# A change to a kernel

A Trainium2 kernel in raw Bass. Each change is traced through the code before it is run; then its result is given, and at the end why.

## The inputs

From the reference program:

~~~python
kernel_name = 'mk_gnn_resnorm_d1_gnn_r8_727a1e'
~~~

The reference program's inputs, by name, type and shape:

~~~text
x: float32 [12500, 128]
src: int32 [212500]
dst: int32 [212500]
edge_attr_16: float32 [212500, 16]
L0_gnn_ee_w1: float32 [16, 128]
L0_gnn_ee_b1: float32 [128]
L0_gnn_ee_g1: float32 [128]
L0_gnn_ee_bb1: float32 [128]
L0_gnn_ee_w2: float32 [128, 128]
L0_gnn_ee_b2: float32 [128]
L0_gnn_mlp_w1: float32 [128, 128]
L0_gnn_mlp_b1: float32 [128]
L0_gnn_mlp_g1: float32 [128]
L0_gnn_mlp_bb1: float32 [128]
L0_gnn_mlp_w2: float32 [128, 128]
L0_gnn_mlp_b2: float32 [128]
L0_gnn_mlp_g2: float32 [128]
L0_gnn_mlp_bb2: float32 [128]
~~~

## The kernel

This version passes the check below. Parts that the changes do not touch are left out, as marked.

~~~python
from contextlib import ExitStack
import numpy as np
import concourse.bass as bass
from concourse import mybir
F32, F32R, I32, BF16 = mybir.dt.float32, mybir.dt.float32r, mybir.dt.int32, mybir.dt.bfloat16
ALU = mybir.AluOpType
ACT = mybir.ActivationFunctionType
AX_X = mybir.AxisListType.X
P = 128
N, E, D, ED = 12500, 212500, 128, 16
EPS = 1e-5
GROUP_TILES = 8
# ... lines 13 to 19 stand in the diff
PAIR = 2
PARTS = 4
BODY = 4
BODIES = GROUPS // BODY
GROUP_COLS = GROUP_EDGES // PAIR
GRAM_COLS, GRAM_SLOTS = 1024, 4
GRAM_LOADS = TILES * ED // GRAM_COLS
GRAM_BODIES = GRAM_LOADS // GRAM_SLOTS
GRAM_REST = GRAM_LOADS % GRAM_SLOTS
CHUNK = 512
CHUNKS = N // CHUNK
# ... lines 31 to 45 stand in the diff
            return ctx.enter_context(nc.sbuf_tensor(name, shape, dt))
        def sem(name):
            return ctx.enter_context(nc.semaphore(name))
        table = sb("table", [P, 2, NT])
        rows = sb("rows", [P, 4, GROUP_TILES * D])
        onehot = sb("onehot", [P, 2, GROUP_TILES, WINDOW])
# ... lines 52 to 54 left out
        dst_i = sb("dst_i", [P, TILES], I32)
        dst_f = sb("dst_f", [P, TILES])
        rel = sb("rel", [P, TILES])
        idx = sb("idx", [P, 2, 2 * GROUP_TILES], I32)
        iota = sb("iota_sb", [P, WINDOW])
        ident = sb("ident_sb", [P, P])
# ... lines 61 to 68 stand in the diff
        ee_w1high = sb("ee_w1high", [P, PAIR * D], F32R)
        ee_w1parts = sb("ee_w1parts", [P, PAIR * D], F32R)
        ee_shift = sb("ee_shift", [P, D])
        ee_negshift = sb("ee_negshift", [P, D])
        shift_col = sb("shift_col", [P, 1])
        per_edge = sb("per_edge", [P, 1])
        low_rows = sb("low_rows_sb", [P, 2])
        ee_w1 = sb("ee_w1_sb", [ED, D])
        ee_w2 = sb("ee_w2_sb", [D, D])
        mlp_w1 = sb("mlp_w1_sb", [D, D])
        mlp_w2 = sb("mlp_w2_sb", [D, D])
# ... lines 80 to 83 left out
        stage_o = sb("stage_o", [P, 2, CHUNK])
# ... lines 85 to 91 left out
        cov1 = sb("cov1", [ED, ED])
        prod = sb("prod", [ED, 2, D])
        bnrow = sb("bnrow", [P, 5, D])
        base_min = sb("base_min", [BASE_ROWS, 2])
        base0 = sb("base0", [P, GROUPS])
        base = sb("base", [P, GROUPS])
        base_i = sb("base_i", [1, GROUPS], I32)
        wide = sb("wide", [P, 4])
        rounds_i = sb("rounds_i", [1, 1], I32)
        bn_parts = sb("bn_parts", [P, CHUNKS + 1, 6])
# ... lines 102 to 111 stand in the diff
        weights_in, dst_in, groups_in, base_out, base_in = (
            sem(n) for n in ("weights_in", "dst_in", "groups_in", "base_out", "base_in"))
# ... lines 114 to 127 stand in the diff
                def reload(s, i):
                    sp.wait_ge(gram_done, i * GRAM_SLOTS + (s + 1 - GRAM_SLOTS))
                    sp.wait_ge(gram_summed, i * GRAM_SLOTS + (s + 1 - GRAM_SLOTS))
# ... lines 131 to 136 stand in the diff
                for s in range(GRAM_REST):
                    reload(s, GRAM_BODIES)
            @block.scalar
            def _(act):
                for t, n in ((ident, "ident"), (iota, "iota"), (block_mask, "block_mask"), (fold, "fold"),
                             (ee_w1bd, "ee_w1bd"), (low_rows, "low_rows"), (ee_w1, "ee_w1"), (ee_w2, "ee_w2"),
                             (mlp_w1, "mlp_w1"), (mlp_w2, "mlp_w2")):
                    act.dma_start(t[:], a[n]).then_inc(weights_in, 16)
                for k, n in enumerate(("ee_b1", "ee_g1", "ee_bb1")):
                    act.dma_start(rowvec[:, k, :], a[n].rearrange("(o d) -> o d", o=1).broadcast_to([P, D])
                                  ).then_inc(weights_in, 16)
                for k, n in enumerate(("ee_b2", "mlp_b1", "mlp_g1", "mlp_bb1", "mlp_b2", "mlp_g2", "mlp_bb2")):
                    act.dma_start(colvec[:, k:k + 1], a[n].rearrange("(d o) -> d o", o=1)).then_inc(weights_in, 16)
                act.wait_ge(base_ready, 1)
                act.dma_start(base_dram.rearrange("(r two) -> r two", two=2), base_min[:]).then_inc(base_out, 16)
# ... lines 152 to 169 stand in the diff
                    pe.wait_ge(gram_in[s], 16 * (i + 1))
                    for b in range(GRAM_COLS // P):
                        x = rows[:, s, b * P:(b + 1) * P]
                        mm = pe.matmul(ps[:, 0, 0:P], x, x, start=(n == 0 and b == 0), stop=True,
                                       skip_group_check=True)
                    mm.then_inc(gram_done, 1)
                for s in range(GRAM_SLOTS):
                    gram_slot(s, s, 0)
                with pe.Fori(1, GRAM_BODIES) as i:
                    for s in range(GRAM_SLOTS):
# ... lines 180 to 204 stand in the diff
                steps = [0]
                def link(ins):
                    steps[0] += 1
                    ins.then_inc(step, 1)
                    dve.wait_ge(step, steps[0])
                dve.wait_ge(groups_in, 16)
                dve.tensor_reduce(base_min[:], table[0:BASE_ROWS, 1, 0:2 * GROUP_EDGES].bitcast(I32)
# ... lines 212 to 226 stand in the diff
                                      rows[:, s, 0:GRAM_COLS].rearrange("p (n c) -> p c n", c=ED),
                                      AX_X, ALU.add).then_inc(gram_summed, 1)
                with dve.Fori(0, GRAM_BODIES) as i:
                    for s in range(GRAM_SLOTS):
                        sum_slot(s, i)
# ... lines 232 to 237 stand in the diff
                link(dve.tensor_tensor(gram[:], ps[:, 0, 0:P], block_mask[:], ALU.mult))
                dve.wait_ge(pe_step, 1)
                link(dve.tensor_scalar(mean_row[:], ps[0:1, 1, 0:ED], 1.0 / E, None, ALU.mult))
                link(dve.tensor_scalar(mean_col[:], ps[0:ED, 2, 0:1], 1.0 / E, None, ALU.mult))
                link(dve.tensor_copy(gram1[:], ps[:, 3, 0:ED]))
                dve.wait_ge(pe_step, 2)
                link(dve.tensor_scalar(cov1[:], ps[0:ED, 4, 0:ED], 1.0 / E, None, ALU.mult))
                link(dve.tensor_tensor(cov[:], cov1[:], ps[0:ED, 5, 0:ED], ALU.subtract))
                dve.wait_ge(pe_step, 3)
# ... lines 247 to 254 stand in the diff
                link(dve.tensor_tensor(bnrow[:, 4, :], bnrow[:, 3, :], bnrow[:, 1, :], ALU.mult))
                link(dve.tensor_tensor(ee_shift[:], bnrow[:, 4, :], rowvec[:, 2, :], ALU.add))
                dve.tensor_scalar(ee_negshift[:], ee_shift[:], -1.0, None, ALU.mult)
                link(dve.tensor_tensor(ee_w1f[:].rearrange("r (q d) -> r q d", q=PAIR),
                                       ee_w1bd[:].rearrange("r (q d) -> r q d", q=PAIR),
                                       bnrow[:, 1:2, :].broadcast_to([P, PAIR, D]), ALU.mult))
                link(dve.tensor_scalar(ee_w1high[:], ee_w1f[:], low_rows[:, 1:2], None, ALU.mult))
                dve.tensor_tensor(ee_w1parts[:], ee_w1f[:], ee_w1high[:].bitcast(F32), ALU.subtract)
                dve.wait_ge(pe_step, 5)
                link(dve.tensor_copy(shift_col[:], ps[:, 0, 0:1]))
                dve.wait_ge(pe_step, 6)
                link(dve.tensor_tensor(per_edge[:], ps[:, 1, 0:1], colvec[:, 0:1], ALU.add))
# ... lines 267 to 272 stand in the diff
        idx_in = [sem("idx_in0"), sem("idx_in1")]
# ... lines 274 to 284 stand in the diff
                def _(pool):
                    for s in round_sems:
                        pool.sem_clear(s)
                @block.vector
                def _(dve):
                    dve.tensor_tensor(rel[:].rearrange("p (g t) -> p g t", t=GROUP_TILES),
                                      dst_f[:].rearrange("p (g t) -> p g t", t=GROUP_TILES),
                                      base[:].unsqueeze(2).broadcast_to([P, GROUPS, GROUP_TILES]), ALU.subtract)
                    dve.tensor_copy(base_i[:], base[0:1, :])
        def window_sums(dve, kinds):
            def make_onehot(g, u):
                wait(dve, sums_done, g - 1)
                dve.tensor_tensor(onehot[:, u % 2],
                                  iota[:].unsqueeze(1).broadcast_to([P, GROUP_TILES, WINDOW]),
                                  rel[:, bass.ds(g * GROUP_TILES, GROUP_TILES)].unsqueeze(2)
                                  .broadcast_to([P, GROUP_TILES, WINDOW]), ALU.is_equal).then_inc(onehot_done, 1)
            def clamp(g, u):
                dve.wait_ge(features_done, g + 1)
                wait(dve, sums_done, g - 1)
# ... lines 304 to 308 left out
            def add_window(g, u):
                at = dve.value_load(base_i[0:1, bass.ds(g, 1)], min_val=0, max_val=NT - WINDOW)
                dve.wait_ge(sums_done, g + 1)
                wait(dve, added, g)
# ... lines 313 to 315 left out
            def body(i, last=False):
                for u in range(BODY):
                    if not (last and u == BODY - 1):
                        make_onehot(i * BODY + u + 1, u + 1)
                        if kinds == 2:
                            clamp(i * BODY + u + 1, u + 1)
                    add_window(i * BODY + u, u)
            make_onehot(0, 0)
            if kinds == 2:
                clamp(0, 0)
            body(0)
            with dve.Fori(1, BODIES - 1) as i:
# ... lines 328 to 334 stand in the diff
            open_round()
            with nc.Block() as block:
                @block.sync
                def _(sp):
                    def load(i, s):
                        for part in range(PARTS):
                            sp.dma_start(ea[part * PAIR * ED:(part + 1) * PAIR * ED, s, :],
                                         a["edges_t"][:, bass.ds((i * 2 + s) * 2 * GROUP_COLS, 2 * GROUP_COLS)]
                                         ).then_inc(ea_in[s], 16)
                    load(0, 0)
                    load(0, 1)
                    with sp.Fori(1, BODIES) as i:
                        for s in range(2):
                            sp.wait_ge(parts_done, i * BODY + (2 * s - 2))
                            load(i, s)
                @block.scalar
                def _(act):
                    def high(i, u):
                        if u % 2 == 0:
                            act.wait_ge(ea_in[u // 2], 16 * PARTS * (i + 1))
                        wait(act, parts_done, i * BODY + (u - 1))
                        act.activation(ea_high[:, u % 2, :], ea[:, u // 2, (u % 2) * GROUP_COLS:(u % 2 + 1) * GROUP_COLS],
                                       ACT.Copy, scale=low_rows[:, 0:1]).then_inc(high_done, 1)
                    for u in range(BODY):
                        high(0, u)
                    with act.Fori(1, BODIES) as i:
                        for u in range(BODY):
                            high(i, u)
                @block.gpsimd
                def _(pool):
                    def split(i, u):
                        wait(pool, features_done, i * BODY + (u - 1))
                        pool.wait_ge(high_done, i * BODY + u + 1)
                        pool.tensor_tensor(ea_parts[:, u % 2, :],
                                           ea[:, u // 2, (u % 2) * GROUP_COLS:(u % 2 + 1) * GROUP_COLS],
                                           ea_high[:, u % 2, :].bitcast(F32), ALU.subtract).then_inc(parts_done, 1)
                    for u in range(BODY):
                        split(0, u)
                    with pool.Fori(1, BODIES) as i:
                        for u in range(BODY):
                            split(i, u)
                @block.tensor
                def _(pe):
                    def features(g, u):
                        wait(pe, clamped, g - 1)
# ... lines 380 to 385 left out
                    def sums(g, u):
                        wait(pe, added, g - 1)
# ... lines 388 to 408 left out
                @block.vector
                def _(dve):
                    window_sums(dve, kinds=2)
        x_in, h_out = [sem("x_in0"), sem("x_in1")], [sem("h_out0"), sem("h_out1")]
        projected, h_half, h_ready, h_kept, turned, h_copied = (
            sem(n) for n in ("projected", "h_half", "h_ready", "h_kept", "turned", "h_copied"))
        def over_chunks(engine, step_of, slots=2):
            for s in range(slots):
                step_of(s, s, CHUNK)
            with engine.Fori(1, CHUNKS // slots) as i:
# ... lines 419 to 424 stand in the diff
            for k in range(PER):
                tr = pe.transpose(ps[0:n // PER, bank, k * D:(k + 1) * D], source[:, k:n:PER], ident[:])
            return tr
        def rows_of(dram, c, n):
            return dram[bass.ds(c * CHUNK, n), :].rearrange("(p k) d -> p (k d)", k=PER)
        with nc.Block() as block:
            @block.sync
            def _(sp):
# ... lines 433 to 447 stand in the diff
                    wait(pe, h_half, c - 1)
                    pe.matmul(ps[:, s, 0:n], ee_w2[:], table[:, 0, bass.ds(c * CHUNK, n)], start=True, stop=True
                              ).then_inc(projected, 1)
                    if not (isinstance(c, int) and c == 0):
                        turn_h(c - 1, 1 - s, CHUNK)
                def turn_h(c, s, n):
                    pe.wait_ge(h_ready, c + 1)
                    wait(pe, h_copied, c - 1)
                    turn(pe, 2 + s, stage_h[:, s, :], n).then_inc(turned, 1)
                over_chunks(pe, project)
                turn_h(CHUNKS, 0, TAIL)
            @block.vector
            def _(dve):
                def combine(c, s, n):
                    dve.wait_ge(projected, c + 1)
                    wait(dve, turned, c - 1)
                    wait(dve, h_kept, c - 1)
                    dve.scalar_tensor_tensor(stage_h[:, s, 0:n], table[:, 1, bass.ds(c * CHUNK, n)], per_edge[:, 0:1],
                                             ps[:, s, 0:n], ALU.mult, ALU.add).then_inc(h_half, 1)
                    dve.wait_ge(x_in[s], uses(c, s) + 16)
                    dve.wait_ge(h_half, c + 1)
# ... lines 469 to 474 stand in the diff
                    act.wait_ge(h_ready, c + 1)
                    act.copy(table[:, 0, bass.ds(c * CHUNK, n)], stage_h[:, s, 0:n]).then_inc(h_kept, 1)
                    act.wait_ge(turned, c + 1)
# ... lines 478 to 484 stand in the diff
                @block.sync
                def _(sp):
                    def load(i, s):
                        sp.dma_start(idx[:, s, :], a["src_tiles"][:, bass.ds((i * 2 + s) * 2 * GROUP_TILES,
                                                                             2 * GROUP_TILES)]).then_inc(idx_in[s], 16)
                    load(0, 0)
                    load(0, 1)
                    with sp.Fori(1, BODIES) as i:
                        for s in range(2):
                            sp.wait_ge(gathered[2 * s], i * (16 * GROUP_TILES))
                            sp.wait_ge(gathered[2 * s + 1], i * (16 * GROUP_TILES))
                            load(i, s)
                @block.gpsimd
                def _(pool):
                    def body(i):
                        for u in range(BODY):
                            if u % 2 == 0:
                                pool.wait_ge(idx_in[u // 2], 16 * (i + 1))
                            wait(pool, sums_done, i * BODY + (u - 3))
# ... lines 504 to 514 left out
                def _(pe):
                    def body(i):
                        for u in range(BODY):
                            g = i * BODY + u
                            wait(pe, added, g - 1)
                            pe.wait_ge(onehot_done, g + 1)
                            pe.wait_ge(gathered[u], (i + 1) * (16 * GROUP_TILES))
                            for t in range(GROUP_TILES):
                                mm = pe.matmul(ps[:, 4 + 2 * (u % 2), 0:WINDOW], rows[:, u, t * D:(t + 1) * D],
                                               onehot[:, u % 2, t, :], start=(t == 0), stop=(t == GROUP_TILES - 1))
                            mm.then_inc(sums_done, 1)
                    body(0)
                    with pe.Fori(1, BODIES) as i:
                        body(i)
                @block.vector
                def _(dve):
                    window_sums(dve, kinds=1)
        made, kept, stats, ready, bn_root = ([sem(f"{n}{k}") for k in range(2)]
                                    for n in ("made", "kept", "stats", "bn_ready", "bn_root"))
        relued = sem("relued")
        z, y1, y2 = table[:, 0], table[:, 1], table[:, 0]
        for layer in range(2):
# ... lines 537 to 547 stand in the diff
                        wait(pe, kept[layer], c - 3)
                        if layer:
                            pe.wait_ge(relued, c + 1)
                        moving = stage_h[:, s % 2, 0:n] if layer else source[:, bass.ds(c * CHUNK, n)]
                        pe.matmul(ps[:, s, 0:n], weight[:], moving, start=True, stop=True).then_inc(made[layer], 1)
                    over_chunks(pe, dense, slots=4)
                @block.scalar
                def _(act, layer=layer, bias=bias, source=source, out=out):
                    def relu(c, s, n):
                        wait(act, made[1], c - 1)
                        act.activation(stage_h[:, s % 2, 0:n], source[:, bass.ds(c * CHUNK, n)], ACT.Relu,
                                       bias=bn_col[:, 0, 3:4], scale=bn_col[:, 0, 1:2]).then_inc(relued, 1)
                    def keep(c, s, n):
                        act.wait_ge(made[layer], c + 1)
                        act.activation(out[:, bass.ds(c * CHUNK, n)], ps[:, s, 0:n], ACT.Identity,
                                       bias=colvec[:, bias:bias + 1]).then_inc(kept[layer], 1)
                    def relu_and_keep(c, s, n):
                        relu(c, s, n)
                        if not (isinstance(c, int) and c == 0):
                            keep(c - 1, (s - 1) % 4, CHUNK)
                    if layer:
                        over_chunks(act, relu_and_keep, slots=4)
# ... lines 570 to 575 stand in the diff
                        dve.wait_ge(kept[layer], c + 1)
                        dve.bn_stats(bn_parts[:, bass.ds(c, 1), :].rearrange("p o s -> p (o s)"),
                                     out[:, bass.ds(c * CHUNK, n)]).then_inc(stats[layer], 1)
                    over_chunks(dve, measure)
                    dve.wait_ge(stats[layer], CHUNKS + 1)
                    k = [0]
                    def link(ins):
                        k[0] += 1
# ... lines 584 to 590 stand in the diff
                                           bn_col[:, layer, 1:2], ALU.mult))
                    link(dve.tensor_tensor(bn_col[:, layer, 3:4], colvec[:, bias + 2:bias + 3],
                                           bn_col[:, layer, 2:3], ALU.subtract))
        xr_in, out_done = [sem("xr_in0"), sem("xr_in1")], [sem("out0"), sem("out1")]
# ... lines 595 to 614 stand in the diff
                def load(c, s, n):
                    wait(sp, residual, c - 1)
                    sp.dma_start(stage_x[:, s % 2, 0:n], a["x_t"][:, bass.ds(c * CHUNK, n)]).then_inc(xr_in[s % 2], 16)
# ... lines 618 to 624 stand in the diff
            def _(pool):
                def add_x(c, s, n):
                    pool.wait_ge(relu2, c + 1)
                    pool.wait_ge(xr_in[s % 2], uses(c, s % 2) + 16)
                    wait(pool, turned2, c - 1)
                    pool.tensor_tensor(summed[:, s % 2, 0:n], stage_h[:, s % 2, 0:n], stage_x[:, s % 2, 0:n], ALU.add
                                       ).then_inc(residual, 1)
                over_chunks(pool, add_x, slots=SLOTS)
            @block.tensor
# ... lines 634 to 640 stand in the diff
            def _(dve):
                def measure(c, s, n):
                    q = n // PER
                    dve.wait_ge(turned2, c + 1)
                    for k in range(PER):
                        ins = dve.bn_stats(ln_parts[0:q, s, k, :], ps[0:q, s, k * D:(k + 1) * D])
                    ins.then_inc(ln_stat, 1)
                def invert(c, s, n):
                    q = n // PER
                    dve.wait_ge(rooted, c + 1)
                    dve.reciprocal(ln_rstd[0:q, s, 0, :], ln_root[0:q, s, :]).then_inc(ln_inverse, 1)
# ... lines 652 to 659 stand in the diff
                def shift(c, s, n):
                    q = n // PER
                    dve.wait_ge(ln_inverse, c + 1)
                    dve.scalar_tensor_tensor(ln_rstd[0:q, s, 1, :], ln_out[0:q, s, :, 0], -1.0, ln_rstd[0:q, s, 0, :],
                                             ALU.mult, ALU.mult).then_inc(ln_ready, 1)
# ... lines 665 to 674 stand in the diff
            @block.scalar
            def _(act):
                def relu(c, s, n):
                    wait(act, residual, c - 1)
                    act.activation(stage_h[:, s % 2, 0:n], y2[:, bass.ds(c * CHUNK, n)], ACT.Relu,
                                   bias=bn_col[:, 1, 3:4], scale=bn_col[:, 1, 1:2]).then_inc(relu2, 1)
# ... lines 681 to 687 stand in the diff
                    act.wait_ge(ln_ready, c + 1)
                    wait(act, out_done[s % 2], uses(c, s % 2))
                    for k in range(PER):
                        ins = act.activation(stage_o[0:q, s % 2, k * D:(k + 1) * D], ps[0:q, s, k * D:(k + 1) * D],
# ... lines 692 to 698 stand in the diff
    import concourse.bacc as bacc
    from concourse.bass_utils import run_bass_kernel_spmd
    def laid(v):
        return np.ascontiguousarray(v)
    padded = TILES * P
# ... lines 704 to 706 left out
    dst_p = np.full(padded, NO_NODE, dst.dtype)
# ... lines 708 to 742 left out
~~~

## The check

Each version is built for the chip and then run in the instruction-level simulator with its race detector on. The run must end, and the outputs must be finite and agree with the reference within bounds. A version can fail by a data race, a semaphore race, a deadlock, NaN or inf, wrong values, a read of memory that it has not written, or a refusal by the build. The simulator fills memory that was never written with NaN and refuses most reads of bytes that still belong to an earlier tile.

## Change 1, to the kernel above

~~~diff
--- before.py
+++ after.py
@@ -13,7 +13,7 @@
 GROUP_EDGES = GROUP_TILES * P
 GROUPS = -(-E // GROUP_EDGES)
 TILES = GROUPS * GROUP_TILES
-WINDOW = 96
+WINDOW = 80
 ROUNDS_ALL = -(-N // WINDOW)
 NT = ROUNDS_ALL * WINDOW + WINDOW
 NO_NODE = 1 << 20
@@ -31,15 +31,11 @@
 TAIL = N - CHUNKS * CHUNK
 PER = 4
 BASE_ROWS = GROUPS // 2
-assert GROUPS % BODY == 0 and TILES * ED % GRAM_COLS == 0 and CHUNKS % 4 == 0 and TAIL % PER == 0
+assert GROUPS % BODY == 0 and TILES * ED % GRAM_COLS == 0 and CHUNKS % 12 == 0 and TAIL % PER == 0
 def wait(engine, semaphore, value):
     if isinstance(value, int) and value <= 0:
         return
     engine.wait_ge(semaphore, value)
-def inverse_root(pool, out, variance, eps, minus_half, semaphore, value):
-    pool.tensor_tensor(out, variance, eps, ALU.add).then_inc(semaphore, 1)
-    pool.wait_ge(semaphore, value)
-    pool.tensor_tensor(out, out, minus_half, ALU.pow).then_inc(semaphore, 1)
 def build(nc, a):
     with ExitStack() as ctx:
         def sb(name, shape, dt=F32):
@@ -61,8 +57,7 @@
         block_mask = sb("block_mask_sb", [P, P])
         fold = sb("fold_sb", [P, ED])
         ones = sb("ones", [P, P])
-        minus_half = sb("minus_half", [P, D])
-        eps = sb("eps", [P, D])
+        eps = sb("eps", [P, 1])
         ones_bf = sb("ones_bf", [P, P], BF16)
         ee_w1bd = sb("ee_w1bd_sb", [P, PAIR * D])
         ee_w1f = sb("ee_w1f", [P, PAIR * D])
@@ -102,10 +97,10 @@
         bn_out = sb("bn_out", [P, 2, 2])
         bn_col = sb("bn_col", [P, 2, 4])
         summed = sb("summed", [P, 2, CHUNK])
-        ln_parts = sb("ln_parts", [P, 4, PER, 6])
-        ln_out = sb("ln_out", [P, 4, PER, 2])
-        ln_root = sb("ln_root", [P, 4, PER])
-        ln_rstd = sb("ln_rstd", [P, 4, 2, PER])
+        ln_parts = sb("ln_parts", [P, 6, PER, 6])
+        ln_out = sb("ln_out", [P, 6, PER, 2])
+        ln_root = sb("ln_root", [P, 6, PER])
+        ln_rstd = sb("ln_rstd", [P, 6, 2, PER])
         ps = ctx.enter_context(nc.psum_tensor("ps", [P, 8, 512], F32))
         base_dram = nc.dram_tensor("base_scratch", (GROUPS,), F32, kind="Internal").ap()
         h_dram = nc.dram_tensor("h_scratch", (N, D), F32, kind="Internal").ap()
@@ -114,14 +109,13 @@
         gram_in = [sem(f"gram_in{s}") for s in range(GRAM_SLOTS)]
         gram_summed, gram_done = sem("gram_summed"), sem("gram_done")
         base_ready, step, pe_step, cleared = sem("base_ready"), sem("step"), sem("pe_step"), sem("cleared")
-        root_ready = sem("root_ready")
+        root_ready, checked = sem("root_ready"), sem("checked")
         WEIGHTS = 13 + 7
+        def rewind(dve):
+            dve.tensor_scalar(base[:], base0[:], wide[:, 2:3], None, ALU.mult)
         with nc.Block() as block:
             @block.sync
             def _(sp):
-                sp.dma_start(table[0:BASE_ROWS, 1, 0:2 * GROUP_EDGES].bitcast(I32),
-                             a["dst_groups"].rearrange("(r two) e -> r (two e)", two=2)).then_inc(groups_in, 16)
-                sp.dma_start(dst_i[:], a["dst_tiles"]).then_inc(dst_in, 16)
                 def load(s, n):
                     sp.dma_start(rows[:, s, 0:GRAM_COLS],
                                  a["edges"][:, bass.ds(n * GRAM_COLS, GRAM_COLS)]).then_inc(gram_in[s], 16)
@@ -131,6 +125,9 @@
                     load(s, i * GRAM_SLOTS + s)
                 for s in range(GRAM_SLOTS):
                     load(s, s)
+                sp.dma_start(table[0:BASE_ROWS, 1, 0:2 * GROUP_EDGES].bitcast(I32),
+                             a["dst_groups"].rearrange("(r two) e -> r (two e)", two=2)).then_inc(groups_in, 16)
+                sp.dma_start(dst_i[:], a["dst_tiles"]).then_inc(dst_in, 16)
                 with sp.Fori(1, GRAM_BODIES) as i:
                     for s in range(GRAM_SLOTS):
                         reload(s, i)
@@ -152,18 +149,29 @@
                 act.wait_ge(base_out, 16)
                 act.dma_start(base0[:], base_dram.rearrange("(o g) -> o g", o=1).broadcast_to([P, GROUPS])
                               ).then_inc(base_in, 16)
+                act.wait_ge(cleared, 1)
+                act.wait_ge(pe_step, 4)
+                act.activation(bnrow[:, 2, :], ps[:, 7, 0:D], ACT.Sqrt, bias=eps[:]).then_inc(root_ready, 1)
             @block.gpsimd
             def _(pool):
+                pool.memset(eps[:], EPS).then_inc(cleared, 1)
                 pool.memset(ones[:], 1.0).then_inc(cleared, 1)
                 pool.memset(ones_bf[:], 1.0).then_inc(cleared, 1)
-                pool.memset(minus_half[:], -0.5).then_inc(cleared, 1)
-                pool.memset(eps[:], EPS).then_inc(cleared, 1)
                 pool.memset(table[:, 0, :], 0.0).then_inc(cleared, 1)
                 pool.wait_ge(base_ready, 1)
                 pool.memset(table[:, 1, :], 0.0).then_inc(cleared, 1)
-                pool.wait_ge(step, 14)
-                pool.wait_ge(cleared, 4)
-                inverse_root(pool, bnrow[:, 0, :], bnrow[:, 2, :], eps[:], minus_half[:], root_ready, 1)
+                pool.wait_ge(base_in, 16)
+                pool.wait_ge(base_ready, 2)
+                grouped = rel[:].rearrange("p (g t) -> p g t", t=GROUP_TILES)
+                pool.tensor_tensor(grouped, dst_f[:].rearrange("p (g t) -> p g t", t=GROUP_TILES),
+                                   base0[:].unsqueeze(2).broadcast_to([P, GROUPS, GROUP_TILES]), ALU.subtract
+                                   ).then_inc(checked, 1)
+                pool.wait_ge(checked, 1)
+                pool.tensor_scalar(dst_i[:].bitcast(F32), rel[:], NO_NODE / 2.0, None, ALU.is_lt).then_inc(checked, 1)
+                pool.wait_ge(checked, 2)
+                pool.tensor_scalar(rel[:], rel[:], float(WINDOW), None, ALU.is_ge).then_inc(checked, 1)
+                pool.wait_ge(checked, 3)
+                pool.tensor_tensor(rel[:], rel[:], dst_i[:].bitcast(F32), ALU.mult).then_inc(checked, 1)
             @block.tensor
             def _(pe):
                 def gram_slot(n, s, i):
@@ -180,25 +188,25 @@
                         gram_slot(None, s, i)
                 for s in range(GRAM_REST):
                     gram_slot(None, s, GRAM_BODIES)
-                pe.wait_ge(cleared, 1)
-                pe.wait_ge(step, 6)
+                pe.wait_ge(cleared, 2)
+                pe.wait_ge(step, 2)
                 pe.wait_ge(weights_in, 16 * WEIGHTS)
                 pe.matmul(ps[0:1, 1, 0:ED], ones[:, 0:1], part1[:], start=True, stop=True)
                 pe.matmul(ps[0:ED, 2, 0:1], part1[:], ones[:, 0:1], start=True, stop=True)
                 pe.matmul(ps[:, 2, 8:9], ones[:], wide[:, 0:1], start=True, stop=True)
                 pe.matmul(ps[:, 3, 0:ED], gram[:], fold[:], start=True, stop=True).then_inc(pe_step, 1)
-                pe.wait_ge(step, 9)
+                pe.wait_ge(step, 5)
                 pe.matmul(ps[0:ED, 4, 0:ED], fold[:], gram1[:], start=True, stop=True)
                 pe.matmul(ps[0:ED, 5, 0:ED], mean_row[:], mean_row[:], start=True, stop=True).then_inc(pe_step, 1)
-                pe.wait_ge(step, 11)
+                pe.wait_ge(step, 7)
                 pe.matmul(ps[0:ED, 6, 0:D], cov[:], ee_w1[:], start=True, stop=True).then_inc(pe_step, 1)
-                pe.wait_ge(step, 13)
+                pe.wait_ge(step, 9)
                 pe.matmul(ps[:, 7, 0:D], ones[0:ED, :], prod[:, 0, :], start=True, stop=True)
                 pe.matmul(ps[:, 7, D:2 * D], ones[0:ED, :], prod[:, 1, :], start=True, stop=True
                           ).then_inc(pe_step, 1)
-                pe.wait_ge(step, 19)
+                pe.wait_ge(step, 15)
                 pe.matmul(ps[:, 0, 0:1], ee_shift[0:1, :], ones[0:1, 0:1], start=True, stop=True).then_inc(pe_step, 1)
-                pe.wait_ge(step, 22)
+                pe.wait_ge(step, 18)
                 pe.matmul(ps[:, 1, 0:1], ee_w2[:], shift_col[:], start=True, stop=True).then_inc(pe_step, 1)
             @block.vector
             def _(dve):
@@ -212,15 +220,6 @@
                                   .rearrange("r (two e) -> r two e", two=2), AX_X, ALU.min).then_inc(base_ready, 1)
                 dve.wait_ge(dst_in, 16)
                 dve.tensor_copy(dst_f[:], dst_i[:]).then_inc(base_ready, 1)
-                dve.wait_ge(base_in, 16)
-                dve.wait_ge(base_ready, 2)
-                link(dve.tensor_tensor(rel[:].rearrange("p (g t) -> p g t", t=GROUP_TILES),
-                                       dst_f[:].rearrange("p (g t) -> p g t", t=GROUP_TILES),
-                                       base0[:].unsqueeze(2).broadcast_to([P, GROUPS, GROUP_TILES]), ALU.subtract))
-                link(dve.tensor_scalar(dst_i[:].bitcast(F32), rel[:], NO_NODE / 2.0, None, ALU.is_lt))
-                link(dve.scalar_tensor_tensor(rel[:], rel[:], float(WINDOW), dst_i[:].bitcast(F32),
-                                              ALU.is_ge, ALU.mult))
-                link(dve.tensor_reduce(wide[:, 0:1], rel[:], AX_X, ALU.max))
                 def sum_slot(s, i):
                     dve.wait_ge(gram_in[s], 16 * (i + 1))
                     dve.tensor_reduce(part[:, bass.ds(i * GRAM_SLOTS + s, 1), :],
@@ -232,6 +231,8 @@
                 for s in range(GRAM_REST):
                     sum_slot(s, GRAM_BODIES)
                 dve.wait_ge(gram_summed, GRAM_LOADS)
+                dve.wait_ge(checked, 4)
+                dve.tensor_reduce(wide[:, 0:1], rel[:], AX_X, ALU.max)
                 link(dve.tensor_reduce(part1[:], part[:].rearrange("p n c -> p c n"), AX_X, ALU.add))
                 dve.wait_ge(gram_done, GRAM_LOADS)
                 dve.wait_ge(weights_in, 16 * WEIGHTS)
@@ -247,8 +248,8 @@
                 link(dve.tensor_tensor(prod[:, 0, :], ps[0:ED, 6, 0:D], ee_w1[:], ALU.mult))
                 link(dve.tensor_scalar(prod[:, 1, :], ee_w1[:], mean_col[:, 0:1], None, ALU.mult))
                 dve.wait_ge(pe_step, 4)
-                link(dve.tensor_copy(bnrow[:, 2, :], ps[:, 7, 0:D]))
-                dve.wait_ge(root_ready, 2)
+                dve.wait_ge(root_ready, 1)
+                link(dve.reciprocal(bnrow[:, 0, :], bnrow[:, 2, :]))
                 link(dve.tensor_tensor(bnrow[:, 1, :], bnrow[:, 0, :], rowvec[:, 1, :], ALU.mult))
                 link(dve.tensor_tensor(bnrow[:, 2, :], ps[:, 7, D:2 * D], rowvec[:, 0, :], ALU.add))
                 link(dve.tensor_tensor(bnrow[:, 3, :], rowvec[:, 0, :], bnrow[:, 2, :], ALU.subtract))
@@ -267,6 +268,7 @@
                 link(dve.tensor_scalar(wide[:, 1:2], ps[:, 2, 8:9], 0.5, None, ALU.is_ge))
                 link(dve.tensor_scalar(wide[:, 2:3], wide[:, 1:2], -1.0, 1.0, ALU.mult, ALU.add))
                 link(dve.tensor_scalar(rounds_i[:], wide[0:1, 1:2], float(ROUNDS_ALL - 1), 1.0, ALU.mult, ALU.add))
+                rewind(dve)
         ea_in = [sem("ea_in0"), sem("ea_in1")]
         high_done, parts_done, features_done, clamped, onehot_done, sums_done, added = (
             sem(n) for n in ("high_done", "parts_done", "features_done", "clamped", "onehot_done", "sums_done", "added"))
@@ -274,11 +276,6 @@
         gathering = sem("gathering")
         gathered = [sem(f"gathered{s}") for s in range(4)]
         round_sems = [*ea_in, high_done, parts_done, features_done, clamped, onehot_done, sums_done, added, *idx_in, gathering, *gathered]
-        def rewind():
-            with nc.Block() as block:
-                @block.vector
-                def _(dve):
-                    dve.tensor_scalar(base[:], base0[:], wide[:, 2:3], None, ALU.mult)
         def open_round():
             with nc.Block() as block:
                 @block.gpsimd
@@ -328,7 +325,6 @@
                 body(i)
             body(BODIES - 1, last=True)
             dve.tensor_scalar(base[:], base[:], float(WINDOW), None, ALU.add)
-        rewind()
         nc.all_engine_barrier()
         rounds = nc.values_load(rounds_i[0:1, 0:1], min_val=1, max_val=ROUNDS_ALL)
         with nc.Fori(0, rounds):
@@ -419,6 +415,19 @@
                 for s in range(slots):
                     step_of(i * slots + s, s, CHUNK)
             step_of(CHUNKS, CHUNKS % slots, TAIL)
+        def between(c, s, n):
+            pass
+        def lagging(engine, stages, slots):
+            def step_of(c, s, n):
+                for k, stage in enumerate(stages):
+                    if isinstance(c, int) and c < k:
+                        break
+                    stage(c - k, (s - k) % slots, n if k == 0 else CHUNK)
+            over_chunks(engine, step_of, slots=slots)
+            for late in range(1, len(stages)):
+                for k in range(late, len(stages)):
+                    c = CHUNKS + late - k
+                    stages[k](c, c % slots, TAIL if c == CHUNKS else CHUNK)
         def uses(c, s):
             return (c // 2) * 16 if isinstance(c, int) else (c - s) * 8
         def turn(pe, bank, source, n):
@@ -433,15 +442,12 @@
                 def load(c, s, n):
                     wait(sp, h_ready, c - 1)
                     sp.dma_start(stage_x[:, s, 0:n], a["x_t"][:, bass.ds(c * CHUNK, n)]).then_inc(x_in[s], 16)
-                over_chunks(sp, load)
-            @block.gpsimd
-            def _(pool):
                 def store(c, s, n):
-                    pool.wait_ge(h_copied, c + 1)
-                    pool.dma_start(rows_of(h_dram, c, n), stage_o[0:n // PER, s, :]).then_inc(h_out[s], 16)
-                over_chunks(pool, store)
-                pool.wait_ge(h_out[0], 16 * (CHUNKS // 2 + 1))
-                pool.wait_ge(h_out[1], 16 * (CHUNKS // 2))
+                    sp.wait_ge(h_copied, c + 1)
+                    sp.dma_start(rows_of(h_dram, c, n), stage_o[0:n // PER, s, :]).then_inc(h_out[s], 16)
+                lagging(sp, [load, between, store], slots=2)
+                sp.wait_ge(h_out[0], 16 * (CHUNKS // 2 + 1))
+                sp.wait_ge(h_out[1], 16 * (CHUNKS // 2))
             @block.tensor
             def _(pe):
                 def project(c, s, n):
@@ -469,6 +475,7 @@
                     dve.tensor_tensor(stage_h[:, s, 0:n], stage_h[:, s, 0:n], stage_x[:, s, 0:n], ALU.add
                                       ).then_inc(h_ready, 1)
                 over_chunks(dve, combine)
+                rewind(dve)
             @block.scalar
             def _(act):
                 def keep(c, s, n):
@@ -478,7 +485,6 @@
                     wait(act, h_out[s], uses(c, s))
                     act.copy(stage_o[0:n // PER, s, :], ps[0:n // PER, 2 + s, :]).then_inc(h_copied, 1)
                 over_chunks(act, keep)
-        rewind()
         with nc.Fori(0, rounds):
             open_round()
             with nc.Block() as block:
@@ -537,11 +543,6 @@
             weight, bias = (mlp_w1, 1) if layer == 0 else (mlp_w2, 4)
             source, out = (z, y1) if layer == 0 else (y1, y2)
             with nc.Block() as block:
-                @block.gpsimd
-                def _(pool, layer=layer):
-                    pool.wait_ge(ready[layer], 1)
-                    inverse_root(pool, bn_col[:, layer, 0:1], bn_out[:, layer, 1:2], eps[:, 0:1], minus_half[:, 0:1],
-                                 bn_root[layer], 1)
                 @block.tensor
                 def _(pe, layer=layer, weight=weight, source=source):
                     def dense(c, s, n):
@@ -570,6 +571,9 @@
                         keep(CHUNKS, CHUNKS % 4, TAIL)
                     else:
                         over_chunks(act, keep, slots=4)
+                    act.wait_ge(ready[layer], 1)
+                    act.activation(bn_col[:, layer, 2:3], bn_out[:, layer, 1:2], ACT.Sqrt, bias=eps[:]
+                                   ).then_inc(bn_root[layer], 1)
                 @block.vector
                 def _(dve, layer=layer, bias=bias, out=out):
                     def measure(c, s, n):
@@ -584,7 +588,8 @@
                         ins.then_inc(ready[layer], 1)
                         dve.wait_ge(ready[layer], k[0])
                     link(dve.bn_aggr(bn_out[:, layer, :], bn_parts[:]))
-                    dve.wait_ge(bn_root[layer], 2)
+                    dve.wait_ge(bn_root[layer], 1)
+                    link(dve.reciprocal(bn_col[:, layer, 0:1], bn_col[:, layer, 2:3]))
                     link(dve.tensor_tensor(bn_col[:, layer, 1:2], bn_col[:, layer, 0:1],
                                            colvec[:, bias + 1:bias + 2], ALU.mult))
                     link(dve.tensor_tensor(bn_col[:, layer, 2:3], bn_out[:, layer, 0:1],
@@ -595,20 +600,7 @@
         relu2, residual, turned2, ln_stat, measured, rooted, ln_ready, normed = (
             sem(n) for n in ("relu2", "residual", "turned2", "ln_stat", "measured", "rooted", "ln_ready", "normed"))
         ln_inverse = sem("ln_inverse")
-        SLOTS = 4
-        def between(c, s, n):
-            pass
-        def lagging(engine, stages):
-            def step_of(c, s, n):
-                for k, stage in enumerate(stages):
-                    if isinstance(c, int) and c < k:
-                        break
-                    stage(c - k, (s - k) % SLOTS, n if k == 0 else CHUNK)
-            over_chunks(engine, step_of, slots=SLOTS)
-            for late in range(1, len(stages)):
-                for k in range(late, len(stages)):
-                    c = CHUNKS + late - k
-                    stages[k](c, c % SLOTS, TAIL if c == CHUNKS else CHUNK)
+        SLOTS = 6
         with nc.Block() as block:
             @block.sync
             def _(sp):
@@ -618,7 +610,7 @@
                 def store(c, s, n):
                     sp.wait_ge(normed, c + 1)
                     sp.dma_start(rows_of(a["out"], c, n), stage_o[0:n // PER, s % 2, :]).then_inc(out_done[s % 2], 16)
-                lagging(sp, [load, between, between, between, store])
+                lagging(sp, [load, between, between, between, between, store], SLOTS)
                 sp.wait_ge(out_done[0], 16 * (CHUNKS // 2 + 1))
                 sp.wait_ge(out_done[1], 16 * (CHUNKS // 2))
             @block.gpsimd
@@ -634,7 +626,7 @@
             def _(pe):
                 def to_rows(c, s, n):
                     pe.wait_ge(residual, c + 1)
-                    wait(pe, normed, c - 3)
+                    wait(pe, normed, c - (SLOTS - 1))
                     turn(pe, s, summed[:, s % 2, :], n).then_inc(turned2, 1)
                 over_chunks(pe, to_rows, slots=SLOTS)
             @block.vector
@@ -652,8 +644,8 @@
                 def aggregate(c, s, n):
                     q = n // PER
                     dve.wait_ge(ln_stat, c + 1)
-                    if not isinstance(c, int) or c >= 2:
-                        invert(c - 2, (s - 2) % SLOTS, CHUNK)
+                    if not isinstance(c, int) or c >= 3:
+                        invert(c - 3, (s - 3) % SLOTS, CHUNK)
                     for k in range(PER):
                         ins = dve.bn_aggr(ln_out[0:q, s, k, :], ln_parts[0:q, s, k, :])
                     ins.then_inc(measured, 1)
@@ -665,10 +657,10 @@
                 def step_of(c, s, n):
                     measure(c, s, n)
                     aggregate(c, s, n)
-                    if not isinstance(c, int) or c >= 2:
-                        shift(c - 2, (s - 2) % SLOTS, CHUNK)
+                    if not isinstance(c, int) or c >= 3:
+                        shift(c - 3, (s - 3) % SLOTS, CHUNK)
                 over_chunks(dve, step_of, slots=SLOTS)
-                for c in (CHUNKS - 1, CHUNKS):
+                for c in (CHUNKS - 2, CHUNKS - 1, CHUNKS):
                     n = TAIL if c == CHUNKS else CHUNK
                     invert(c, c % SLOTS, n)
                     shift(c, c % SLOTS, n)
@@ -681,7 +673,7 @@
                 def root(c, s, n):
                     q = n // PER
                     act.wait_ge(measured, c + 1)
-                    act.activation(ln_root[0:q, s, :], ln_out[0:q, s, :, 1], ACT.Sqrt, bias=eps[0:q, 0:1]
+                    act.activation(ln_root[0:q, s, :], ln_out[0:q, s, :, 1], ACT.Sqrt, bias=eps[0:q, :]
                                    ).then_inc(rooted, 1)
                 def normalize(c, s, n):
                     q = n // PER
@@ -692,7 +684,7 @@
                                              ACT.Identity, bias=ln_rstd[0:q, s, 1, k:k + 1],
                                              scale=ln_rstd[0:q, s, 0, k:k + 1])
                     ins.then_inc(normed, 1)
-                lagging(act, [relu, between, root, normalize])
+                lagging(act, [relu, between, root, between, normalize], SLOTS)
 def kernel(x, src, dst, edge_attr_16, L0_gnn_ee_w1, L0_gnn_ee_b1, L0_gnn_ee_g1, L0_gnn_ee_bb1, L0_gnn_ee_w2,
            L0_gnn_ee_b2, L0_gnn_mlp_w1, L0_gnn_mlp_b1, L0_gnn_mlp_g1, L0_gnn_mlp_bb1, L0_gnn_mlp_w2,
            L0_gnn_mlp_b2, L0_gnn_mlp_g2, L0_gnn_mlp_bb2):
~~~

### Trace

1. Hunks in order.
- `WINDOW` 96→80, so `ROUNDS_ALL` and `NT` change. The assert now asks `CHUNKS % 12`. `inverse_root` is gone.
- `minus_half` is removed and `eps` becomes [P,1]. The ln buffers go from 4 to 6 slots.
- Semaphore `checked` and the helper `rewind(dve)` are new. The group and dst loads move behind four gram loads.
- Act gains a Sqrt from bank 7 into `bnrow[:, 2]`. Pool gains the four window-check operations on `rel` and `dst_i`.
- PE `step` waits drop by 4, and its `cleared` wait goes 1→2.
- DVE loses the check and gains an unlinked max into `wide`, a reciprocal, and `rewind` at the end.
- `lagging` and `between` move up. The h stores go from Pool to SP. The second `rewind` sits in the h block.
- BN roots go to Act plus a DVE reciprocal.
- The LN pipeline has `SLOTS = 6`, with lags for store 5, normalize 4 and invert/shift 3.

2. Constants. `GROUPS`=208, `TILES`=1664, `GRAM_LOADS`=26, so 6 bodies and 2 rest. `CHUNKS`=24 and `TAIL`=212, so the assert holds. `ROUNDS_ALL`=157 and `NT`=12640. The last wide base is 156·80=12480, and the bound `NT - WINDOW` is 12560. A narrow base is at most 12499. Both stay inside, and the `table` memsets cover all of `NT`. The ln buffers grow by 352 bytes per partition while `minus_half` and `eps` shrink by 1020, so space falls.

3. Could a 1024-edge group span more than 80 nodes? At 17 edges per node it averages about 60. If one did, `wide` selects 157 rounds advanced by `float(WINDOW)`, which is slow but still complete. The host line for `iota` is left out; the SBUF side is `[P, WINDOW]`.

4. `step` count by hand: part1 1, gram 2, mean_row 3, mean_col 4, gram1 5, cov1 6, cov 7, prod0 8, prod1 9, reciprocal 10, bnrow1 11, bnrow2 12, bnrow3 13, bnrow4 14, ee_shift 15, ee_w1f 16, ee_w1high 17, shift_col 18. PE waits 2, 5, 7, 9, 15 and 18, each landing on its operand's producer.

5. Is `wide[:, 0:1]` complete when PE reads it at step 2? The max is unlinked, but two later DVE instructions carry increments 1 and 2. The Trainium skill gives VectorE a strict FIFO with a drain between operations, and an engine-attached increment fires on completion. The increment on the following instruction therefore covers the max.

6. Pool check. `rel` is written after `base_in` 16 and `base_ready` 2, so `base0` and `dst_f` have landed and DVE has finished reading `dst_i`. Each later Pool operation waits `checked` 1, 2, 3. DVE waits `checked` 4 before reading `rel`. All operands are in SBUF. The product (rel ≥ 80)·(rel < NO_NODE/2) equals the old fused result. The comparisons are `tensor_scalar` with immediates; the Trainium skill does not list them as barred on Pool.

7. Did DVE lose its `base_in` wait before `rewind` reads `base0`? It did, but `checked` 4 comes from Pool instructions issued after `pool.wait_ge(base_in, 16)`. The order is transitive. `wide[:, 2:3]` is linked before it.

8. Start-up deadlock: SP issues loads 0 to 3 without waiting, then groups and dst, and only then the reload waits. DVE gets `groups_in` and `dst_in`, then sums. Pool needs `base_in`, which Act issues after `base_ready` 1 and `base_out`. Act then waits `pe_step` 4, having already issued every weight load. PE and DVE reach `pe_step` 4 without `root_ready`. Nothing here forms a cycle.

9. Is `eps` written before Act's Sqrt? Its memset is first and gives `cleared` 1. `ones` gives 2, which PE waits. Bank 7 is read by Act while DVE sits at `dve.wait_ge(root_ready, 1)`, so no two engines meet there. DVE overwrites `bnrow[:, 2]` at step 12, after the linked reciprocal. Sqrt(var+eps) then 1/x matches pow −0.5.

10. h block, SP. Steps 0 and 1 only load. The loop's i=1 does load(2), store(0), load(3), store(1). Step 24 does load(24), store(22); the tail gives store(23), then store(24) with 212. Final waits 16·13 and 16·12 match 13 even and 12 odd stores. Load(c) needs chunk c−2 combined. Store(c−2) needs its copy, whose turn PE issues after projecting c−1; the printed `h_half` wait there asks only for chunk c−3. Act's copy of chunk c−2 needs store(c−4), issued two steps earlier. The printed waits close no cycle. Two stores on one `h_out[s]` never overlap, because Act waits `uses(c, s)` before refilling `stage_o`.

11. The second `rewind` writes `base` while no other engine in that block uses it. `base_i` is rebuilt in `open_round`, after the block ends.

12. BN roots. Act waits `ready` 1 from `bn_aggr`, then writes column 2. DVE waits `bn_root` 1, and the reciprocal is linked. Column 2 is overwritten two links later. Act's wait stands after its last keep, which `measure` needs, so DVE can reach `bn_aggr`.

13. LN slots. With 6 slots the prefix is chunks 0..5, the loop i=1..3 covers 6..23, and the tail is chunk 24 in slot 0. Slot parity equals chunk parity because 6 is even, also after `(s-k)%6`. For c=6i+s, `uses(c, s%2)` is (c−s%2)·8, correct for two buffers. PE writes banks 0..5 only. At c=6 it waits `normed` 1, at c=15 `normed` 10, at c=24 `normed` 19: always chunk c−6 normalized.

14. Small LN buffers. `ln_out[s]` reuse at aggregate(c) follows shift(c−6) on DVE, and invert(c−6) had waited `rooted`. `ln_root[s]` is rewritten after `measured` c+1, which follows invert(c−6). `ln_rstd[s]` is rewritten after `turned2` c+1, which itself follows `normed` c−5. All three are ordered.

15. LN deadlock, middle trip t=12. Act does relu(12), root(10), normalize(8). Normalize(8) needs shift(8), in DVE step 11, which needs chunk 11 turned, so relu(11) from Act step 11. Shift(8) also needs root(8), from Act step 10. It needs store(6) too, from SP step 11. SP step 12's store(7) needs normalize(7), Act step 11. Load(12) needs residual of chunk 10. Every dependency of Act's and SP's step 12 points to an earlier step.

16. Last trips. DVE step 24 handles invert/shift 21, then 22, 23, 24. Act step 24 does root 22 and normalize 20; the drain does root 23 with normalize 21, root 24 with 22, then 23 and 24. SP step 24 stores 19; the drain stores 20..24. No chunk is missed or doubled.

17. Weighing: no fault was found. The riskiest new access is `rewind(dve)` reading `base0` without its own DMA wait; `dve.wait_ge(checked, 4)` closes it. Remaining doubt lies in Pool's comparison forms and the unseen host `iota`. The forecast is a pass.

Verdict before the run: it passes the check (chance of passing: 86 in 100).

### Result

The version passed the check.

## Why change 1 passed

A near version deadlocked:

~~~text
DeadlockException: Deadlock detected!
simulate(): machine quiescent with 14 timeline(s) still parked — deadlock:
  Core 0: DVE waits for PE, PE waits for DVE.
  The program has branches, so an instruction said to be still to come may never run.
  Core 0: DVE is stuck at I-392 (TensorTensor, kernel.py:267): pe_step (Sem113) is 5 and must be >= 6. PE I-280 (Matmult, kernel.py:210) would add 1, but PE is stuck at it.
  Core 0: PE is stuck at I-280 (Matmult, kernel.py:210): step (Sem112) is 18 and must be >= 19. DVE I-392 (TensorTensor, kernel.py:267) would add 1, but DVE is stuck at it; 3 more instructions would add to it.
[cut]
~~~

From that version to this one:

~~~diff
--- before.py
+++ after.py
@@ -205,7 +205,7 @@
                 pe.matmul(ps[:, 7, D:2 * D], ones[0:ED, :], prod[:, 1, :], start=True, stop=True
                           ).then_inc(pe_step, 1)
-                pe.wait_ge(step, 16)
+                pe.wait_ge(step, 15)
                 pe.matmul(ps[:, 0, 0:1], ee_shift[0:1, :], ones[0:1, 0:1], start=True, stop=True).then_inc(pe_step, 1)
-                pe.wait_ge(step, 19)
+                pe.wait_ge(step, 18)
                 pe.matmul(ps[:, 1, 0:1], ee_w2[:], shift_col[:], start=True, stop=True).then_inc(pe_step, 1)
             @block.vector
~~~

The easiest place to break is the renumbering of the `step` waits on PE. Removing the four linked window-check operations from DVE shifts every count after them, and one link changed kind: `tensor_copy` became `reciprocal`. Counting the `link` calls gives prod's second row 9, the reciprocal 10, `ee_shift` 15, `ee_w1f` 16, `ee_w1high` 17, `shift_col` 18 and `per_edge` 19.

PE needs `ee_shift` for the matmul behind `pe.wait_ge(step, 15)` and `shift_col` for the one behind `pe.wait_ge(step, 18)`. `per_edge` comes after `dve.wait_ge(pe_step, 6)`, and that sixth increment belongs to the matmul behind the second wait. So 18 is both the earliest count that covers `shift_col` and the last one that DVE can reach before it needs the sixth `pe_step` increment.

The near version had 16 and 19. The 16 was only late, since `ee_w1f` supplies it before DVE waits for `pe_step` 5. The 19 closed a cycle: the message shows PE I-280 with `step` at 18 needing 19, and DVE I-392 with `pe_step` at 5 needing 6, each being the other's supplier. The rule comes from the code and the message: a wait may not count an increment that lies behind its own result. Whether 16 alone would pass was not run.

On a chip. No chip run of this version is shown, and a pass in the simulator leaves that open.

The trace in hindsight. The forecast was right. Step 4 decided it: it counted the first 18 increments and matched waits 2, 5, 7, 9, 15 and 18 to their producers, though it did not say that 19 would be `per_edge`, behind `pe_step` 6. Recounted, its numbers hold, as do the 352 and 1020 bytes, 157 rounds, and the drains of step 16. Step 15 is false in one phrase: after shift(8) it says "It needs store(6) too"; the wait on `out_done` stands in `normalize`, so normalize(8) needs store(6). The conclusion there is unaffected. Step 3 left the host `iota` open and step 6 left Pool's comparison forms open; the pass settles both for this check. Step 10 rested on printed waits.

To carry over. When linked operations are added to or removed from one engine's chain, recount every wait on that semaphore to its producer, and check that no wait counts an increment which itself waits for the result behind that wait.
